# A change to a kernel

A Trainium2 kernel in raw Bass. Each change is traced through the code before it is run; then its result is given, and at the end why.

## The inputs

From the reference program:

~~~python
kernel_name = 'mk_adj_resnorm_d4_adj_r2_21c3e9'
~~~

The reference program's inputs, by name, type and shape:

~~~text
x: float32 [8192, 128]
adj: int32 [8192, 8192]
L0_gnn_a: float32 [256, 1]
L1_gnn_W_fc: float32 [128, 128]
L1_gnn_b_fc: float32 [128]
L1_gnn_w_att: float32 [256]
L1_gnn_b_att: float32 []
L2_gnn_W_w: float32 [128, 128]
L2_gnn_W_b: float32 [128]
L2_gnn_a: float32 [256, 1]
L3_gnn_W: float32 [128, 128]
L3_gnn_a: float32 [256, 1]
~~~

## The kernel

This version passes the check below. Parts that the changes do not touch are left out, as marked.

~~~python
from contextlib import ExitStack
import concourse.bass as bass
from concourse import mybir
P = 128
D = 128
TILES = 4
W = TILES * P
CHUNKS = 8
# ... lines 9 to 28 stand in the diff
OPENED = 2
COMPARED = 1
SQUASHED = TILES - COMPARED
STEEP = 100.0
SLOPE = [0.01, None, 0.2, 0.2]
# ... lines 34 to 37 left out
VC = D + 1
DL = D - 1
# ... lines 40 to 48 left out
class Chain:
    def __init__(self, engine, semaphore):
        self.engine, self.semaphore, self.at = engine, semaphore, 0
    def then(self, instruction):
        instruction.then_inc(self.semaphore, 1)
        self.at = self.at + 1
        self.engine.wait_ge(self.semaphore, self.at)
def gat4(nc, x, adj, a0, w1, b1, a1, w2, b2, a2, w3, a3, out):
    N = x.shape[0]
    NB = N // P
    S = NB // TILES
    PARTS = NB // PB
    NC = NB // 2
    EARLY = NB - TILES
    TAIL = [6, 6, 6, 9]
    with ExitStack() as ctx:
        def sb(name, shape, dt, stack=ctx):
            return stack.enter_context(nc.sbuf_tensor(name, shape, dt))
        def sem(name):
            return ctx.enter_context(nc.semaphore(name))
        X = sb("X", [P, NB, D], F32)
        mask = sb("mask", [P, SLOTS0, TILES * PCOLS], U8)
        ident = sb("ident", [P, P], F32)
        ones = sb("ones", [P, P], F32)
# ... lines 73 to 79 stand in the diff
        bdot = sb("bdot", [P, 2], F32)
        beta = sb("beta", [P, 1], F32)
        scores = sb("scores", [P, NB, 2], F32)
# ... lines 83 to 88 stand in the diff
        tpart = sb("tpart", [P, 1], F32)
        tdiag = sb("tdiag", [P, P], F32)
        tmax = sb("tmax", [P, 1], F32)
        sbias = sb("sbias", [P, 1], F32)
        ccols = [sb("ccol0", [P, NB], F32), sb("ccol1", [P, NB], F32)]
# ... lines 94 to 96 left out
        vcol = sb("vcol", [P, NB], F32)
        lcol = sb("lcol", [P, NB], F32)
# ... lines 99 to 102 left out
        flag = sb("flag", [P, TILES], F32)
        den = sb("den", [P, TILES], F32)
        rinv = sb("rinv", [P, TILES], F32)
        G = sb("G", [P, TILES, D], F32)
        Z = sb("Z", [P, TILES, D], F32)
# ... lines 108 to 115 left out
        aggr = sb("aggr", [P, W], F32)
# ... lines 117 to 119 left out
        with ExitStack() as stack:
# ... lines 121 to 125 left out
            y0_r = sb("y0_r", [P, PARTS * PS, 2, D], F32R, stack)
            y0_raw = sb("y0_raw", [P, PS, D], F32, stack)
# ... lines 128 to 131 left out
        with ExitStack() as stack:
            bits_r = sb("bits_r", [P, RING, 2, W], F32R, stack)
            y1_r = sb("y1_r", [P, NB, 2, D], F32R, stack)
            y1_raw = sb("y1_raw", [P, 2, TILES, D], F32, stack)
        full = sb("full", [P, RING, W], F32)
        split = sb("split", [P, RING, W], F32)
        y_full = sb("y_full", [P, NC, D], F32)
        y_split_r = sb("y_split_r", [P, NC, 2, D], F32R)
        split_hi = sb("split_hi", [P, RING, W], F32R)
        split_lo = sb("split_lo", [P, RING, W], F32R)
# ... lines 142 to 147 stand in the diff
        adj_loaded = [sem(f"adj_loaded{t}") for t in range(TILES)]
        mask_saved = [sem(f"mask_saved{m}") for m in range(PARTS)]
        mask_loaded = [sem(f"mask_loaded{m}") for m in range(PARTS)]
# ... lines 151 to 210 left out
        y0_made = sem("y0_made")
        y0_more = sem("y0_more")
# ... lines 213 to 219 stand in the diff
        w_made = sem("w_made")
        w_high_made = sem("w_high_made")
# ... lines 222 to 227 stand in the diff
        bias_kept = sem("bias_kept")
        dve_waited = sem("dve_waited")
        act_waited = sem("act_waited")
        pe_waited = sem("pe_waited")
# ... lines 232 to 237 left out
        def quads_of(l, m):
            part = mask[:, m % SLOTS0, :] if l == 0 or m < SLOTS0 else mask_b[:, m - SLOTS0, :]
            return part.rearrange("p (t c i b) -> p t c i b", t=TILES, c=QUADS, b=QB)
        turned = mask[:, :, :].rearrange("p m (t w) -> p m t w", t=TILES).bitcast(F32)
        bytes32 = bytes_in[:, :, :].bitcast(F32)
        def sumsT(slot):
            return ps[:, bass.ds(slot, 1), :].rearrange("p k i -> p (k i)")
        NAT = ps[:, 2:4, :].rearrange("p k (t e) -> p (k t) e", t=2)
# ... lines 246 to 254 left out
        HAS_S = (0, 2, 3)
        s_before = {l: sum(S for k in HAS_S if k < l) for l in range(LAYERS)}
        def w_sums(s):
# ... lines 258 to 263 stand in the diff
        def is_split0(k):
            return k % OCT >= F8
        def full0_of(m, k):
            return m * PF + k // OCT * F8 + k % OCT
        def full0_count(s, f):
            return s * PARTS * PF + f
        def split0_of(m, k):
            return m * PS + k // OCT * S8 + k % OCT - F8
        def split0_count(s, n):
            return s * PARTS * PS + n
        def fulls_of(j):
            return [OCT * (i // F8) + i % F8 for i in range(THIRDS[j], THIRDS[j + 1])]
        def split_count(l, s, c):
            return ((l - 2) * S + s) * NC + c
# ... lines 278 to 283 left out
        def early_w(l):
            return S + 2 * (l - 2)
# ... lines 286 to 289 left out
        def _(sp):
# ... lines 291 to 309 left out
            def superblock0(s, last):
                for m in range(PARTS):
# ... lines 312 to 317 left out
                    sp.sem_inc(sp_waited, 1)
# ... lines 319 to 323 left out
            def load_part(l, s, m):
                if l == 1 and isinstance(s, int):
                    if m < SLOTS0:
                        sp.wait_ge(mask_saved[m + SLOTS0], 16 * S)
                        sp.wait_ge(split0_made, split0_count(S - 1, PS * (m + SLOTS0 + 1)))
# ... lines 329 to 334 left out
                sp.sem_inc(sp_waited, 1)
# ... lines 336 to 344 left out
        def _(pool):
            nc.gpsimd.memset(ident[:, :], 0.0).then_inc(ident_zeroed, 1)
            nc.gpsimd.memset(power[:, :], -0.5).then_inc(ident_zeroed, 1)
            pool.wait_ge(ident_zeroed, 2)
            nc.gpsimd.affine_select(out=ident[:, :], in_=ident[:, :], compare_op=ALU.not_equal, fill=1.0, base=0,
                                    pattern=[[-1, P]], channel_multiplier=1).then_inc(ident_made, 1)
            pool.sem_inc(low0_made, SPLITS0)
            pool.sem_inc(low_made, RING)
            def norm(l, s):
                pool.wait_ge(moments_made, 2 * (l * S + s + 1))
# ... lines 355 to 361 stand in the diff
            def add_new(l, s):
                n = l * S + s
                pool.wait_ge(x_new, n + 1)
                if not (isinstance(n, int) and n == 0):
                    pool.wait_ge(x_added, n)
                nc.gpsimd.tensor_tensor(xsums[:, :, :], xsums[:, :, :], Xnew[:, :, :], ALU.add).then_inc(x_added, 1)
# ... lines 368 to 376 left out
            def low_values(l, q):
# ... lines 378 to 382 left out
                else:
                    b = slice(2 * q, 2 * q + 2)
                    nc.gpsimd.tensor_tensor(y_split_r[:, b, 1, :], y_split_raw[:, q % 2, :, :],
                                            y_split_r[:, b, 0, :].bitcast(F32), ALU.subtract).then_inc(y_made, 1)
            def low_weights0(s, n):
                pool.wait_ge(high0_made, split0_count(s, n + 1))
                nc.gpsimd.tensor_tensor(low0[:, n % HALVES0, :], split0[:, n % SPLITS0, :],
                                        high0[:, n % HALVES0, :].bitcast(F32), ALU.subtract).then_inc(low0_made, 1)
            def low_values0(m):
                pool.wait_ge(y0_high, m + 1)
                n = slice(PS * m, PS * (m + 1))
                nc.gpsimd.tensor_tensor(y0_r[:, n, 1, :], y0_raw[:, :, :], y0_r[:, n, 0, :].bitcast(F32),
                                        ALU.subtract).then_inc(y0_low, 1)
            def superblock0(s, first, last):
                for m in range(PARTS):
                    for j in range(PS):
# ... lines 399 to 406 stand in the diff
                            add_new(0, s - 1)
            def superblock(l, s, first):
                before = (l - 1, S - 1) if first else (l, s - 1)
                for c in range(NC):
                    low_weights(l, s, c)
                    if first and c % 2 == 1 and c // 2 + AHEAD < S:
                        low_values(l, c // 2 + AHEAD)
                    if c == (13 if first else 2 * CHUNKS - 1):
# ... lines 415 to 425 stand in the diff
            with pool.Fori(1, S - 1) as s:
                superblock0(s, False, False)
# ... lines 428 to 432 left out
            zero_sums(1)
            with pool.Fori(0, S - 1) as s:
# ... lines 435 to 441 stand in the diff
                    superblock(l, s, False)
            norm(LAYERS - 1, S - 1)
        @block.scalar
        def _(act):
            act.sem_inc(x_kept, 16)
            act.dma_start(arows[0][:, :, :].rearrange("p h k -> p (h k)"),
                          a0.rearrange("(a k) -> a k", a=1).broadcast_to([P, 2 * D])).then_inc(scores_loaded, 16)
            for l, a in ((1, a1), (2, a2), (3, a3)):
                with nc.allow_non_contiguous_dma(reason="256 numbers"):
# ... lines 451 to 453 left out
            for l, b in ((1, b1), (2, b2)):
                act.dma_start(bias_rows[l][:, :], b.rearrange("(a d) -> a d", a=1).broadcast_to([P, D]))\
                    .then_inc(consts_loaded, 16)
            with nc.allow_non_contiguous_dma(reason="128 numbers"):
                act.dma_start(bcol[:, :], b2.rearrange("(d a) -> d a", a=1)).then_inc(consts_loaded, 16)
            for l, w in ((1, w1), (2, w2), (3, w3)):
                act.dma_start(Wnat[l][:, 0:D], w[DL:D, :].broadcast_to([P, D])).then_inc(consts_loaded, 16)
# ... lines 461 to 468 left out
            def keep_piece(s, m, t):
                n = (s * PARTS + m) * TILES + t
                act.wait_ge(piece_turned, n + 1)
                if t == 0 and m >= SLOTS0:
                    act.wait_ge(split0_made, split0_count(s, PS * (m - SLOTS0 + 1)))
                    act.wait_ge(mask_saved[m - SLOTS0], 16 * (s + 1))
                elif t == 0 and not (isinstance(s, int) and s == 0):
                    act.wait_ge(split0_made, split0_count(s - 1, PS * (m + SLOTS0 + 1)))
                    act.wait_ge(mask_saved[m + SLOTS0], 16 * s)
                nc.scalar.activation(turned[:, m % SLOTS0, t, :], ps[:, 4 + t % 2, :], ACT.Copy)\
                    .then_inc(piece_kept, 1)
            def high_values(l, q):
# ... lines 481 to 483 left out
                for t in range(0 if l == 1 else 1, TILES, 1 if l == 1 else 2):
                    k = TILES * q + t
                    to = raw[:, q % 2, t if l == 1 else t // 2, :]
                    rows = Xnew[:, t, 0:DL] if l > 1 and q == S - 1 else X[:, k, 0:DL]
                    nc.scalar.activation(to[:, 0:DL], rows, ACT.Identity, scale=vcol[:, k:k + 1])
                v = vcol[:, TILES * q:TILES * (q + 1)]
                if l > 1:
                    v = v.rearrange("p (c b) -> p c b", b=2)[:, :, 1]
                nc.scalar.activation(raw[:, q % 2, :, DL], v, ACT.Copy).then_inc(y_raw_made, 1)
# ... lines 493 to 523 stand in the diff
                                            bias=lcol[:, k:k + 1])
            def raw_value0(m, j):
                if j == 0 and m:
                    act.wait_ge(y0_low, m)
                for i in range(SIXTHS[j], SIXTHS[j + 1]):
                    done = value0(m, OCT * (i // S8) + F8 + i % S8, y0_raw[:, i, 0:DL])
                if j == QUADS - 1:
                    q = slice(PS * m, PS * (m + 1))
                    v = vcol[:, :].rearrange("p (o b) -> p o b", b=OCT)
                    nc.scalar.activation(y0_raw[:, :, DL].rearrange("p (o b) -> p o b", b=S8),
                                         v[:, OCTS * m:OCTS * (m + 1), F8:OCT], ACT.Copy).then_inc(y0_kept, 1)
                    act.wait_ge(y0_kept, m + 1)
                    nc.scalar.activation(y0_r[:, q, 0, :], y0_raw[:, :, :], ACT.Copy).then_inc(y0_high, 1)
            def between(l):
# ... lines 538 to 543 left out
                act.wait_ge(exponents_made, l + 1)
                if l == 0:
                    nc.scalar.activation(ccols[0][:, :], ccols[0][:, :], ACT.Exp)
# ... lines 547 to 558 stand in the diff
                    v = vcol[:, :].rearrange("p (o b) -> p o b", b=OCT)
                    nc.scalar.activation(y0[:, :, DL].rearrange("p (o b) -> p o b", b=F8), v[:, :, 0:F8],
                                         ACT.Copy).then_inc(y0_tagged, 1)
# ... lines 562 to 565 left out
                    nc.scalar.activation(mean[:, :], mean_sums(0), ACT.Copy, scale=1.0 / N).then_inc(mean_kept, 1)
# ... lines 567 to 572 left out
            def lay_rows(l):
# ... lines 574 to 576 left out
                nc.scalar.activation(ps[:, 5, 0:2 * D], arows[l + 1][:, :, :].rearrange("p h k -> p (h k)"), ACT.Copy)\
                    .then_inc(arows_laid, 1)
            def join_exps(l, part):
                n = early_w(l) + part
                k = (slice(0, EARLY), slice(EARLY, NB))[part]
                if part == 0:
                    act.wait_ge(x_kept, 16 * l * S)
                    act.wait_ge(exponents_made, l + 1)
                else:
                    act.wait_ge(late_asked, l - 1)
                c = ccols[l % 2]
# ... lines 588 to 594 stand in the diff
                    act.wait_ge(exps_made, l + 1)
                else:
# ... lines 597 to 603 stand in the diff
                    act.wait_ge(split0_free, HALVES0 + split0_count(s + 1, 0))
                elif l == 1:
                    act.wait_ge(pair_free, RING + (s + 1) * NC)
                else:
                    act.wait_ge(split_free, RING + split_count(l, s + 1, 0))
                nc.scalar.activation(aggr[:, :], sumsT(s % 2), ACT.Copy).then_inc(aggr_kept, 1)
            def elu(s):
                act.wait_ge(elu_asked, s + 1)
                nc.scalar.activation(G[:, :, :], G[:, :, :], ACT.Exp).then_inc(elu_done, 1)
            def normalise(l, s):
                act.wait_ge(norm_ready, l * S + s + 1)
                if l < LAYERS - 1:
                    act.wait_ge(scored, (l + 1) * S + s)
                    if not (isinstance(s, int) and l * S + s == 0):
# ... lines 618 to 624 left out
                if l < LAYERS - 1:
                    act.dma_start(X[:, bass.ds(TILES * s, TILES), :], Xnew[:, :, :]).then_inc(x_kept, 16)
# ... lines 627 to 629 left out
            def high_weights0(s, m, j):
                n = PS * m + j
                act.wait_ge(split0_made, split0_count(s, n + 1))
                act.wait_ge(split0_free, split0_count(s, n + 1))
                nc.scalar.activation(high0[:, n % HALVES0, :], split0[:, n % SPLITS0, :], ACT.Copy)\
                    .then_inc(high0_made, 1)
            def superblock0(s, first, last):
                if first:
                    high_weights0(s, 0, 0)
                for m in range(PARTS):
                    end = m == PARTS - 1
                    def squash_next(t):
                        if m + 2 < PARTS or not last:
                            squash_piece(s if m + 2 < PARTS else s + 1, (m + 2) % PARTS, t)
                    if m == 0 and not first:
                        keep_sums(0, s - 1)
                    for t in range(TILES):
                        if t in (1, 3):
                            high_weights0(s, m, (t + 1) // 2)
                        if not end or not last:
                            keep_piece(s if not end else s + 1, (m + 1) % PARTS, t)
                        if first and not end:
                            if m == 0:
                                for k in fulls_of(t):
                                    done = value0(1, k, y0[:, full0_of(1, k), 0:DL])
                                done.then_inc(y0_more, 1)
# ... lines 656 to 672 stand in the diff
                keep_sums(l, s)
                if l == LAYERS - 1:
                    elu(s)
                normalise(l, s)
            def superblock(l, s, first, last):
                before = (l - 1, S - 1) if first else (l, s - 1)
                for c in range(NC):
                    if first and c == 0:
                        keep_sums(*before)
                    act.wait_ge(split_made, split_count(l, s, c + 1))
# ... lines 683 to 690 stand in the diff
                            lay_rows(l)
                    if last and l < LAYERS - 1 and c == NC - 2:
# ... lines 693 to 697 left out
                    if c == CHUNKS + 3 and before[0] == LAYERS - 1:
# ... lines 699 to 701 left out
                if last and l < LAYERS - 1:
# ... lines 703 to 720 left out
            act.wait_ge(x_kept, 16 * (LAYERS * S + 1))
        @block.tensor
        def _(pe):
            pe.sem_inc(full0_free, RING)
            pe.sem_inc(split0_free, HALVES0)
            pe.sem_inc(pair_free, RING)
# ... lines 727 to 743 left out
            def make_constants():
                pe.wait_ge(consts_loaded, 16 * 12)
                pe.wait_ge(mean_kept, 1)
                for l in (1, 2, 3):
                    pe.transpose(ps[:, 2, 0:P], Wl[l][:, :], ident[:, :]).then_inc(w_turned, 1)
# ... lines 749 to 759 left out
            def sum_input(k):
                pe.wait_ge(x_loaded[k], 16)
                for b in range(PB * k, PB * (k + 1)):
                    last = pe.matmul(mean_sums(0), ones[:, :], X[:, b, :], start=b == 0, stop=b == NB - 1)
# ... lines 764 to 772 stand in the diff
                                     w_diag[:, part, :, :].rearrange("p t i -> p (t i)"),
                                     start=part == 0, stop=part == 1)
                last.then_inc(w_spread, 1)
# ... lines 776 to 778 left out
            def between(l):
                if l == 0:
# ... lines 781 to 787 left out
                    spread_w(0, 0)
# ... lines 789 to 805 left out
            def superblock0(s, first, last):
                to = sumsT(s % 2)
                def low_pass(n, ends):
                    pe.wait_ge(low0_made, SPLITS0 + split0_count(s, n + 1))
                    pe.matmul(to, y0_r[:, n, 0, :], low0[:, n % HALVES0, :], start=False, stop=ends,
                              skip_group_check=True).then_inc(split0_free, 1)
                owed = None
                constants = make_constants() if first else None
                for m in range(PARTS):
# ... lines 815 to 822 left out
                    for c in range(CHUNKS):
                        opens, ends = m + c == 0, end and c == CHUNKS - 1
                        for b in range(2):
                            k = at0(c, b)
                            if is_split0(k):
# ... lines 828 to 831 left out
                                for part in range(2):
                                    pe.matmul(to, y0_r[:, n, part, :], high0[:, n % HALVES0, :], start=False,
                                              stop=False, skip_group_check=True)
                                owed = n
                            else:
                                f = full0_of(m, k)
                                pe.wait_ge(full0_made, full0_count(s, f + 1))
                                pe.matmul(to, y0[:, f, :], full0[:, f % RING, :], start=opens and b == 0, stop=False,
                                          skip_group_check=True).then_inc(full0_free, 1)
# ... lines 841 to 844 left out
                            next(constants, None)
                        if c < TILES and (not end or not last):
# ... lines 847 to 854 stand in the diff
                    pe.wait_ge(bias_kept, 1)
# ... lines 856 to 870 stand in the diff
                def low_pass(c):
                    pe.wait_ge(low_made, RING + split_count(l, s, c + 1))
                    pe.matmul(to, y_split_r[:, c, 0, :], split_lo[:, c % RING, :], start=False, stop=c == NC - 1,
                              skip_group_check=True).then_inc(split_free, 1)
                for c in range(NC):
                    if l > 1 and first and (c % CHUNKS == 0 or c == NC - 2):
                        pe.wait_ge(y_full_made, (l - 2) * (PARTS + 1) + c // CHUNKS + (2 if c == NC - 2 else 1))
                    if l == 1 and first and c % 2 == 0:
                        pe.wait_ge(y_made, y_count(l, c // 2 + 1))
                    opens, ends = c == 0, c == NC - 1
                    if l == 1:
                        pe.wait_ge(pair_made, s * NC + c + 1)
                        for b in range(2):
                            for part in range(2):
                                mm = pe.matmul(to, y1_r[:, 2 * c + b, part, :], bits_r[:, c % RING, b, :],
                                               start=opens and b + part == 0, stop=ends and b + part == 2,
                                               skip_group_check=True)
                        mm.then_inc(pair_free, 1)
                    else:
                        pe.wait_ge(full_made, split_count(l, s, c + 1))
                        pe.matmul(to, y_full[:, c, :], full[:, c % RING, :], start=opens, stop=False,
                                  skip_group_check=True).then_inc(full_free, 1)
# ... lines 893 to 895 left out
                            pe.wait_ge(y_made, y_count(l, c // 2 + 1))
                        high = split_hi[:, c % RING, :]
# ... lines 898 to 905 stand in the diff
                        spread_tparts(l + 1, early_max(l + 1))
                    if c == JOIN and first and l > 1:
# ... lines 908 to 910 left out
                if l > 1:
                    low_pass(NC - 1)
                if first and l > 1:
                    make_mean(l)
                if last and l < LAYERS - 1:
                    spread_w(l + 1, 0)
            pe.sem_inc(full_free, RING)
            pe.sem_inc(split_free, RING)
# ... lines 919 to 933 left out
        def _(dve):
            chain = Chain(dve, vec_step)
# ... lines 936 to 939 left out
            def compare_piece(s, m, t):
                g = s * PARTS + m
                dve.wait_ge(adj_loaded[t], 16 * (g + 1))
                if not (isinstance(g, int) and g == 0):
                    dve.wait_ge(piece_turned, (g - 1) * TILES + t + 1)
                nc.vector.tensor_scalar(bytes_in[:, t, :], adj_in[:, t, :], 0.0, None, ALU.is_gt)\
                    .then_inc(piece_first if isinstance(g, int) and g == 0 else piece_compared, 1)
            def score_rows(l, s, t, rows, which=None):
                if t == 0 and not (isinstance(s, int) and s == 0 and l == 0):
# ... lines 949 to 951 left out
                for h in which or ((0, 1) if l in HAS_S else (1,)):
                    last = nc.vector.scalar_tensor_tensor(
                        (G, Z)[h][:, t, :], rows, 1.0, arows_of(l, h), ALU.mult, ALU.mult,
                        accum_out=scores[:, bass.ds(TILES * s + t, 1), h])
# ... lines 956 to 964 stand in the diff
                for t in range(TILES):
                    score_rows(0, s, t, X[:, TILES * s + t, :], (1,))
            def score_s(s, t):
                n = nc.vector.scalar_tensor_tensor(
                    G[:, t, :], X[:, bass.ds(TILES * s + t, 1), :].rearrange("p a d -> p (a d)"), 1.0,
                    arows[0][:, 0, :], ALU.mult, ALU.mult, accum_out=scores[:, bass.ds(TILES * s + t, 1), 0])
                if t == TILES - 1:
                    n.then_inc(s_scored, 1)
                    dve.wait_ge(s_scored, s + 1)
                    nc.vector.tensor_scalar(wcol[:, bass.ds(TILES * s, TILES)], scores[:, bass.ds(TILES * s, TILES), 0],
                                            tmax[:, 0:1], CAP / (1.0 - SLOPE[0]), ALU.add, ALU.min)\
                        .then_inc(w_asked, 1)
            def make_constants():
                step = Chain(dve, const_step)
                dve.wait_ge(consts_loaded, 16 * 12)
                nc.vector.tensor_scalar(bcols[:, :], ones[:, :], bcol[:, 0:1], None, ALU.mult).then_inc(fills_made, 1)
                for l in (1, 2, 3):
                    step.then(nc.vector.tensor_tensor(Wnat[l][:, 0:D], Wl[l][:, :], Wnat[l][:, 0:D], ALU.subtract))
                    nc.vector.tensor_copy(Wnat[l][:, D:VC], ident[:, DL:D]).then_inc(wnat_made, 1)
                for l in bias_rows:
                    nc.vector.scalar_tensor_tensor(Wnat[l][:, 0:D], bias_rows[l][:, :], ident[:, DL:D],
                                                   Wnat[l][:, 0:D], ALU.mult, ALU.add).then_inc(wnat_made, 1)
# ... lines 987 to 1003 left out
            def between(l):
# ... lines 1005 to 1023 left out
                if l == 0:
# ... lines 1025 to 1031 left out
                    nc.vector.tensor_tensor(
                        fulls, fulls,
                        vcol[:, k].rearrange("p (q b a) -> p q b a", b=OCT, a=1)[:, :, 0:F8, :]
                        .broadcast_to([P, OCTS, F8, DL]), ALU.mult).then_inc(y0_made, 1)
# ... lines 1036 to 1043 left out
            def ask_max(l, part):
                k = (slice(0, EARLY), slice(EARLY, NB))[part]
                dve.wait_ge(scored, l * S + S - 1 + part)
# ... lines 1047 to 1049 left out
            def join_exponents(l, part):
                k = (slice(0, EARLY), slice(EARLY, NB))[part]
                top = (tmax, tlast)[part]
                dve.wait_ge(tparts_spread, (early_max, late_max)[part](l))
# ... lines 1054 to 1067 left out
                nc.vector.tensor_scalar(vcol[:, k], scores[:, k, 1], base[:, 0:1], KAPPA[l], ALU.subtract, ALU.subtract)\
                    .then_inc(late_asked if part else exponents_made, 1)
            def full_values(m):
# ... lines 1071 to 1074 left out
                nc.vector.tensor_tensor(y_full[:, c, 0:DL],
                                        X[:, :, :].rearrange("p (c b) d -> p c b d", b=2)[:, c, 0, 0:DL],
                                        v.broadcast_to([P, n, DL]), ALU.mult).then_inc(y_full_made, 1)
            def last_values(l):
# ... lines 1079 to 1081 left out
                nc.vector.tensor_tensor(y_full[:, NC - 2:NC, 0:DL],
                                        Xnew[:, :, :].rearrange("p (c b) d -> p c b d", b=2)[:, :, 0, 0:DL],
                                        v.broadcast_to([P, 2, DL]), ALU.mult).then_inc(y_full_made, 1)
# ... lines 1085 to 1091 left out
            def step(l, s, slot, m, c):
                if l == 1:
                    dve.wait_ge(pair_free, s * NC + CHUNKS * m + c + 1)
                for b in range(2):
# ... lines 1096 to 1109 left out
                    elif b == 0:
                        if l == 2 and isinstance(s, int) and s == 0 and CHUNKS * m + c < RING:
                            dve.wait_ge(pair_free, RING + (S - 1) * NC + 3 * CHUNKS + c // 2 + 1)
                        dve.wait_ge(full_free, split_count(l, s, CHUNKS * m) + c + 1)
                        to, made = full[:, c % RING, :], full_made
                    else:
                        if l == 2 and isinstance(s, int) and s == 0 and CHUNKS * m + c < RING:
                            dve.wait_ge(pair_free, RING + (S - 1) * NC + 3 * CHUNKS + RING // 2 + c // 2 + 1)
                        dve.wait_ge(low_made, split_count(l, s, CHUNKS * m) + c + 1)
                        to, made = split[:, c % RING, :], split_made
                    bits = quads_of(l, m)[:, :, bass.ds(k // QB, 1), :, k % QB].rearrange("p t c i -> p t (c i)")
# ... lines 1121 to 1123 left out
                    else:
                        rows = ps[:, 6 + slot, :]
                        done = nc.vector.scalar_tensor_tensor(
                            weights, rows.rearrange("p (t i) -> p t i", t=TILES),
                            ccols[l % 2][:, bass.ds(PB * m + k, 1)], bits, ALU.max, ALU.mult)
                    if made:
                        done.then_inc(made, 1)
# ... lines 1131 to 1140 stand in the diff
                dve.wait_ge(scored, (l + 1) * S + (s if l < LAYERS - 1 else 0))
                if l == LAYERS - 1:
                    dve.wait_ge(x_new, l * S + s)
                for t in range(TILES):
                    if l < LAYERS - 1:
                        g = nc.vector.scalar_tensor_tensor(G[:, t, :], mean_of(l), flag[:, t:t + 1],
                                                           X[:, bass.ds(TILES * s + t, 1), :].rearrange("p a d -> p (a d)"),
                                                           ALU.mult, ALU.add)
                    else:
                        g = nc.vector.tensor_scalar(G[:, t, :], mean_of(l), flag[:, t:t + 1], None, ALU.mult)
# ... lines 1151 to 1158 stand in the diff
                if l == LAYERS - 1:
                    nc.vector.tensor_scalar(G[:, :, :], Z[:, :, :], 0.0, None, ALU.min).then_inc(elu_asked, 1)
                    chain.then(nc.vector.tensor_scalar(Z[:, :, :], Z[:, :, :], 0.0, None, ALU.max))
                    yield
                    dve.wait_ge(elu_done, s + 1)
                    chain.then(nc.vector.scalar_tensor_tensor(Z[:, :, :], G[:, :, :], -1.0, Z[:, :, :],
                                                              ALU.add, ALU.add))
                    yield
                    chain.then(nc.vector.tensor_tensor(Z[:, :, :], Z[:, :, :], old, ALU.add))
                    yield
                for t in range(TILES):
                    b = nc.vector.bn_stats(stats[:, t, :], Z[:, t, :])
                chain.then(b)
                yield
                dve.sem_inc(dve_waited, 1)
# ... lines 1174 to 1176 left out
                nc.vector.tensor_scalar(spread[:, :], mv[:, :, 1], EPS, None, ALU.add).then_inc(moments_made, 1)
                nc.vector.tensor_scalar(minus[:, :], mv[:, :, 0], -1.0, None, ALU.mult).then_inc(moments_made, 1)
            def superblock(l, s, slot, first, last, base):
# ... lines 1180 to 1184 left out
                for m in range(PARTS):
# ... lines 1186 to 1188 left out
                    if l != 1 and m == 0:
                        dve.wait_ge(w_spread, w_count(l, s) + 1)
# ... lines 1191 to 1270 left out
~~~

## The check

Each version is built for the chip and then run in the instruction-level simulator with its race detector on. The run must end, and the outputs must be finite and agree with the reference within bounds. A version can fail by a data race, a semaphore race, a deadlock, NaN or inf, wrong values, a read of memory that it has not written, or a refusal by the build. The simulator fills memory that was never written with NaN and refuses most reads of bytes that still belong to an earlier tile.

## Change 1, to the kernel above

~~~diff
--- before.py
+++ after.py
@@ -9,20 +9,20 @@
 PB = 2 * CHUNKS
 PCOLS = PB * P
 RING = 8
-SPLITS0 = 6
-HALVES0 = 3
+SPLITS0 = 4
+HALVES0 = 2
 SLOTS0 = 2
 OCT = 8
-F8 = 5
-ORDER0 = [0, 1, 5, 2, 3, 6, 4, 7]
+F8 = 6
+ORDER0 = [0, 1, 2, 6, 3, 4, 5, 7]
 QB = 4
 QUADS = PB // QB
 OCTS = PB // OCT
 S8 = OCT - F8
 PF = OCTS * F8
 PS = OCTS * S8
-THIRDS = [0, 3, 6, 8, 10]
-SIXTHS = [0, 2, 4, 5, 6]
+THIRDS = [0, 3, 6, 9, 12]
+SIXTHS = [0, 1, 2, 3, 4]
 LAYERS = 4
 AHEAD = 1
 JOIN = 26
@@ -73,7 +73,7 @@
         Wl = {1: sb("W1", [P, D], F32), 2: sb("W2", [P, D], F32), 3: sb("W3", [P, D], F32)}
         acol = {l: sb(f"acol{l}", [P, 2], F32) for l in (1, 2, 3)}
         arows = {l: sb(f"arows{l}", [P, 2, D], F32) for l in (1, 2, 3)}
-        Wnat = {l: sb(f"Wnat{l}", [P, VC], F32) for l in range(LAYERS)}
+        Wnat = {l: sb(f"Wnat{l}", [P, VC], F32) for l in range(1, LAYERS)}
         bias_rows = {1: sb("bias1", [P, D], F32), 2: sb("bias2", [P, D], F32)}
         bcol = sb("bcol", [P, 1], F32)
         half = sb("half", [P, 1], F32)
@@ -83,6 +83,7 @@
         tcol = sb("tcol", [P, NB], F32)
         wcol = sb("wcol", [P, NB], F32)
         w_diag = sb("w_diag", [P, 2, TILES, P], F32R)
+        w_rows = sb("w_rows", [P, W], F32)
         w_high = sb("w_high", [P, NB], F32R)
         w_low = sb("w_low", [P, NB], F32)
         ones_r = sb("ones_r", [P, P], F32R)
@@ -142,6 +143,7 @@
         y_split_raw = sb("y_split_raw", [P, 2, 2, D], F32)
         ps = ctx.enter_context(nc.psum_tensor("ps", [P, 8, 512], F32))
         scratch = nc.dram_tensor("mask_scratch", (S, PARTS, P, TILES * PCOLS), U8, kind="Internal").ap()
+        w_line = nc.dram_tensor("w_line", (W,), F32, kind="Internal").ap()
         x_loaded = [sem(f"x_loaded{k}") for k in range(4)]
         consts_loaded = sem("consts_loaded")
         scores_loaded = sem("scores_loaded")
@@ -213,7 +215,6 @@
         y0_kept = sem("y0_kept")
         y0_high = sem("y0_high")
         y0_low = sem("y0_low")
-        wnat0_made = sem("wnat0_made")
         y_made = sem("y_made")
         s_scored = sem("s_scored")
         w_asked = sem("w_asked")
@@ -222,6 +223,8 @@
         w_low_made = sem("w_low_made")
         ones_cast = sem("ones_cast")
         diag_made = sem("diag_made")
+        w_lined = sem("w_lined")
+        w_laid = sem("w_laid")
         w_spread = sem("w_spread")
         vec_step = sem("vec_step")
         const_step = sem("const_step")
@@ -258,6 +261,8 @@
             return ps[:, bass.ds(6 + s % 2, 1), :].rearrange("p a i -> p (a i)")
         def w_count(l, s):
             return s_before[l] + s
+        def line_count(l, s):
+            return HAS_S.index(l) * (S - 1) + s
         def at0(c, b):
             n = 2 * c + b
             return OCT * (n // OCT) + ORDER0[n % OCT]
@@ -355,7 +360,8 @@
                 nc.gpsimd.tensor_tensor(rstd[:, :], spread[:, :], power[:, :], ALU.pow).then_inc(rstd_made, 1)
                 pool.wait_ge(rstd_made, l * S + s + 1)
                 nc.gpsimd.tensor_tensor(shift[:, :], minus[:, :], rstd[:, :], ALU.mult).then_inc(norm_ready, 1)
-            def low_w(n, columns):
+            def low_w(n):
+                columns = slice(0, TILES)
                 pool.wait_ge(w_high_made, n + 1)
                 nc.gpsimd.tensor_tensor(w_low[:, columns], wcol[:, columns], w_high[:, columns].bitcast(F32),
                                         ALU.subtract).then_inc(w_low_made, 1)
@@ -399,8 +405,6 @@
                         if first and j == PS - 1 and m + 1 < PARTS:
                             low_values0(m + 1)
                         low_weights0(s, PS * m + j)
-                        if m == 0 and j == PS - 1 and not last:
-                            low_w(s + 1, bass.ds(TILES * (s + 1), TILES))
                         if m == 1 and j == PS - 1 and not first:
                             norm(0, s - 1)
                         if m == 2 and j == 1 and not first:
@@ -415,11 +419,9 @@
                         norm(*before)
                     if c == 3 * CHUNKS and before[0] < LAYERS - 1:
                         add_new(*before)
-                    if first and c == NC - 3:
-                        low_w(early_w(l) + 1, slice(EARLY, NB))
                 if first and l < LAYERS - 1:
                     zero_sums(l)
-            low_w(0, slice(0, TILES))
+            low_w(0)
             zero_sums(0)
             low_values0(0)
             superblock0(0, True, False)
@@ -435,7 +437,7 @@
                 norm(1, s)
                 add_new(1, s)
             for l in (2, 3):
-                low_w(early_w(l), slice(0, EARLY))
+                low_w(HAS_S.index(l))
                 low_values(l, 0)
                 superblock(l, 0, True)
                 with pool.Fori(1, S) as s:
@@ -493,31 +495,42 @@
                 act.wait_ge(y_raw_made, y_count(l, q + 1))
                 to = y1_r[:, TILES * q:TILES * (q + 1), 0, :] if l == 1 else y_split_r[:, 2 * q:2 * q + 2, 0, :]
                 nc.scalar.activation(to, raw[:, q % 2, :, :], ACT.Copy).then_inc(y_high_made, 1)
-            def high_diag(l, s):
-                n = w_count(l, s)
+            def exp_w(s):
+                w = wcol[:, bass.ds(TILES * s, TILES)]
+                act.wait_ge(w_asked, s + 1)
+                act.sem_inc(act_waited, 1)
+                nc.scalar.activation(w, w, ACT.Exp, scale=1.0 - SLOPE[0]).then_inc(w_made, 1)
+                act.wait_ge(w_made, s + 1)
+            def line_w(l, s):
+                if l > 1:
+                    act.wait_ge(w_made, early_w(l) + (1 if isinstance(s, int) else 2))
+                with nc.allow_non_contiguous_dma(reason="512 numbers"):
+                    act.dma_start(w_line.rearrange("(t p) -> p t", p=P), wcol[:, bass.ds(TILES * s, TILES)])\
+                        .then_inc(w_lined, 16)
+            def lay_w(l, s):
+                n = line_count(l, s)
+                act.wait_ge(w_lined, 16 * n)
+                act.sem_inc(act_waited, 1)
+                act.wait_ge(w_spread, w_count(l, s))
+                act.dma_start(w_rows[:, :], w_line.rearrange("(a w) -> a w", a=1).broadcast_to([P, W])).then_inc(w_laid, 16)
+            def copy_w(l, s):
+                act.wait_ge(w_laid, 16 * line_count(l, s))
+                act.sem_inc(act_waited, 1)
+                nc.scalar.activation(w_sums(s), w_rows[:, :], ACT.Copy).then_inc(w_spread, 1)
+            def high_diag(l):
                 if l == 0:
-                    w = wcol[:, bass.ds(TILES * s, TILES)]
-                    act.wait_ge(w_asked, s + 1)
-                    act.sem_inc(act_waited, 1)
-                    nc.scalar.activation(w, w, ACT.Exp, scale=1.0 - SLOPE[l]).then_inc(w_made, 1)
-                    act.wait_ge(w_made, s + 1)
-                    nc.scalar.activation(w_high[:, bass.ds(TILES * s, TILES)], w, ACT.Copy).then_inc(w_high_made, 1)
-                if not (isinstance(n, int) and n == 0):
-                    act.wait_ge(w_spread, n)
-                act.sem_inc(act_waited, 1)
+                    exp_w(0)
+                    nc.scalar.activation(w_high[:, 0:TILES], wcol[:, 0:TILES], ACT.Copy).then_inc(w_high_made, 1)
                 for t in range(TILES):
-                    nc.scalar.activation(w_diag[:, 0, t, :], ident[:, :], ACT.Identity,
-                                         scale=wcol[:, bass.ds(TILES * s + t, 1)])
-            def low_diag(l, s):
-                act.wait_ge(w_low_made, s + 1 if l == 0 else early_w(l) + (1 if isinstance(s, int) else 2))
-                act.sem_inc(act_waited, 1)
+                    nc.scalar.activation(w_diag[:, 0, t, :], ident[:, :], ACT.Identity, scale=wcol[:, t:t + 1])
+            def low_diag(l):
+                act.wait_ge(w_low_made, HAS_S.index(l) + 1)
                 for t in range(TILES):
-                    last = nc.scalar.activation(w_diag[:, 1, t, :], ident[:, :], ACT.Identity,
-                                                scale=w_low[:, bass.ds(TILES * s + t, 1)])
+                    last = nc.scalar.activation(w_diag[:, 1, t, :], ident[:, :], ACT.Identity, scale=w_low[:, t:t + 1])
                 last.then_inc(diag_made, 1)
-            def make_diag(l, s):
-                high_diag(l, s)
-                low_diag(l, s)
+            def make_diag(l):
+                high_diag(l)
+                low_diag(l)
             def value0(m, k, to):
                 k = PB * m + k
                 return nc.scalar.activation(to, X[:, k, 0:DL], ACT.Identity, scale=vcol[:, k:k + 1],
@@ -547,12 +560,12 @@
                 nc.scalar.activation(vcol[:, :], vcol[:, :], ACT.Exp).then_inc(exps_made, 1)
                 act.wait_ge(exps_made, l + 1)
                 if l in HAS_S:
-                    high_diag(l, 0)
+                    high_diag(l)
                 if l == 0:
                     for t in range(OPENED):
                         keep_piece(0, 0, t)
                 if l in HAS_S:
-                    low_diag(l, 0)
+                    low_diag(l)
                 if l == 0:
                     for t in range(OPENED, TILES):
                         keep_piece(0, 0, t)
@@ -588,7 +601,8 @@
                 nc.scalar.activation(c[:, k], c[:, k], ACT.Exp)
                 nc.scalar.activation(wcol[:, k], wcol[:, k], ACT.Exp, scale=1.0 - SLOPE[l]).then_inc(w_made, 1)
                 act.wait_ge(w_made, n + 1)
-                nc.scalar.activation(w_high[:, k], wcol[:, k], ACT.Copy).then_inc(w_high_made, 1)
+                if part == 0:
+                    nc.scalar.activation(w_high[:, 0:TILES], wcol[:, 0:TILES], ACT.Copy).then_inc(w_high_made, 1)
                 done = nc.scalar.activation(vcol[:, k], vcol[:, k], ACT.Exp)
                 if part == 0:
                     done.then_inc(exps_made, 1)
@@ -597,7 +611,7 @@
                     done.then_inc(late_made, 1)
                     act.wait_ge(late_made, l - 1)
             def join_values(l):
-                make_diag(l, 0)
+                make_diag(l)
                 high_values(l, 0)
             def keep_sums(l, s):
                 if l == 0:
@@ -656,17 +670,18 @@
                             raw_value0(m + 1, t)
                         if t == 1:
                             squash_next(1)
+                    squash_next(2)
                     high_weights0(s, m, 3)
-                    squash_next(2)
-                    high_weights0(s, m, 4)
                     squash_next(3)
-                    high_weights0(s, m, 5)
                     if m == 0 and not last:
-                        high_diag(0, s + 1)
+                        exp_w(s + 1)
+                        line_w(0, s + 1)
+                    if m == 1 and not last:
+                        lay_w(0, s + 1)
+                    if m == 2 and not last:
+                        copy_w(0, s + 1)
                     if not end or not last:
                         high_weights0(s if not end else s + 1, (m + 1) % PARTS, 0)
-                    if m == 0 and not last:
-                        low_diag(0, s + 1)
                     if m == 1 and not first:
                         normalise(0, s - 1)
             def tail(l, s):
@@ -683,8 +698,8 @@
                     act.wait_ge(split_free, split_count(l, s, c + 1))
                     nc.scalar.activation(split_hi[:, c % RING, :], split[:, c % RING, :], ACT.Copy)\
                         .then_inc(high_made, 1)
-                    if c == 3 and not last:
-                        make_diag(l, s + 1)
+                    if not last and c in (3, 10, 18):
+                        {3: line_w, 10: lay_w, 18: copy_w}[c](l, s + 1)
                     if first and c == NC - 5:
                         join_exps(l, 1)
                         if l < LAYERS - 1:
@@ -764,9 +779,9 @@
                 if k == PARTS - 1:
                     last.then_inc(mean_summed, 1)
             def spread_w(l, s):
-                n = w_count(l, s)
+                n = HAS_S.index(l)
                 pe.wait_ge(diag_made, n + 1)
-                if isinstance(n, int) and n == 0:
+                if n == 0:
                     pe.wait_ge(ones_cast, 1)
                 for part in range(2):
                     last = pe.matmul(w_sums(s), ones_r[:, :],
@@ -847,8 +862,6 @@
                             turn_piece(s if not end else s + 1, (m + 1) % PARTS, c)
                         if m == 0 and c == 1 and not first:
                             natural_sums(0, s - 1)
-                        if m == 2 and c == 5 and not last:
-                            spread_w(0, s + 1)
                 low_pass(owed, True)
                 if first:
                     pe.wait_ge(arows_kept, 3)
@@ -856,15 +869,18 @@
             def natural_sums(l, s):
                 pe.wait_ge(aggr_kept, l * S + s + 1)
                 if l == 0 and isinstance(s, int) and s == 0:
-                    pe.wait_ge(wnat0_made, 1)
+                    pe.sem_inc(pe_waited, 1)
                 elif l == 0:
                     pe.sem_inc(pe_waited, 1)
                     pe.wait_ge(sums_read, s)
                 else:
                     pe.wait_ge(sums_read, l * S + s)
                 for t in range(TILES):
-                    last = pe.matmul(NAT[:, t, 0:VC], aggr[:, t * P:(t + 1) * P], Wnat[l][:, :],
-                                     start=t % 2 == 0, stop=True, skip_group_check=True)
+                    if l == 0:
+                        last = pe.transpose(NAT[:, t, 0:D], aggr[:, t * P:(t + 1) * P], ident[:, :])
+                    else:
+                        last = pe.matmul(NAT[:, t, 0:VC], aggr[:, t * P:(t + 1) * P], Wnat[l][:, :],
+                                         start=t % 2 == 0, stop=True, skip_group_check=True)
                 last.then_inc(rows_summed, 1)
             def superblock(l, s, first, last):
                 to = sumsT(s % 2)
@@ -898,8 +914,6 @@
                         pe.wait_ge(high_made, split_count(l, s, c + 1))
                         pe.matmul(to, y_split_r[:, c, 0, :], high, start=False, stop=False, skip_group_check=True)
                         pe.matmul(to, y_split_r[:, c, 1, :], high, start=False, stop=False, skip_group_check=True)
-                    if l > 1 and c == 6 and not last:
-                        spread_w(l, s + 1)
                     if c == 1 and (l > 1 or not first):
                         natural_sums(*((l - 1, S - 1) if first else (l, s - 1)))
                     if c == JOIN and last and l < LAYERS - 1:
@@ -956,9 +970,6 @@
                 if t == TILES - 1:
                     last.then_inc(scored, 1)
             dve.wait_ge(ident_made, 1)
-            nc.vector.memset(Wnat[0][:, DL:D], 0.0)
-            nc.vector.tensor_copy(Wnat[0][:, 0:DL], ident[:, 0:DL])
-            nc.vector.tensor_copy(Wnat[0][:, D:VC], ident[:, DL:D]).then_inc(wnat0_made, 1)
             dve.wait_ge(scores_loaded, 16)
             for s in range(S):
                 dve.wait_ge(x_loaded[4 * s // S], 16)
@@ -1131,10 +1142,10 @@
             def tail(l, s, slot, base):
                 chain.at = base
                 old = X[:, bass.ds(TILES * s, TILES), :]
-                got = NAT
+                got, features, weight = NAT, D if l else DL, D if l else DL
                 dve.wait_ge(rows_summed, l * S + s + 1)
-                chain.then(nc.vector.tensor_scalar(flag[:, :], got[:, :, D], 0.0, None, ALU.is_equal))
-                chain.then(nc.vector.tensor_tensor(den[:, :], got[:, :, D], flag[:, :], ALU.add))
+                chain.then(nc.vector.tensor_scalar(flag[:, :], got[:, :, weight], 0.0, None, ALU.is_equal))
+                chain.then(nc.vector.tensor_tensor(den[:, :], got[:, :, weight], flag[:, :], ALU.add))
                 chain.then(nc.vector.reciprocal(rinv[:, :], den[:, :]))
                 yield
                 dve.wait_ge(mean_summed if l else mean_kept, l + 1)
@@ -1151,8 +1162,10 @@
                 chain.then(g)
                 yield
                 for t in range(TILES):
-                    z = nc.vector.scalar_tensor_tensor(Z[:, t, :], got[:, t, 0:D], rinv[:, t:t + 1], G[:, t, :],
-                                                       ALU.mult, ALU.add)
+                    z = nc.vector.scalar_tensor_tensor(Z[:, t, 0:features], got[:, t, 0:features], rinv[:, t:t + 1],
+                                                       G[:, t, 0:features], ALU.mult, ALU.add)
+                if l == 0:
+                    z = nc.vector.tensor_copy(Z[:, :, DL], G[:, :, DL])
                 z.then_inc(sums_read, 1)
                 dve.wait_ge(sums_read, l * S + s + 1)
                 yield
~~~

### Trace

1. The hunks in order.
 - Constants: SPLITS0 6→4, HALVES0 3→2, F8 5→6, new ORDER0, THIRDS and SIXTHS. They touch `y0`, `y0_r`, `y0_raw`, `full0`, `split0`, `high0` and `low0`.
 - `Wnat[0]` and `wnat0_made` go. `w_rows` (SBUF, 2048 bytes per partition), `w_line` (DRAM), `w_lined`, `w_laid` and `line_count` come.
 - Pool: `low_w` covers columns 0:4 only, and its calls inside the superblocks go.
 - ACT: `exp_w`, `line_w`, `lay_w` and `copy_w` replace the per-superblock diagonals. The diagonals stay for s = 0. `join_exps` and the order in `superblock0` change.
 - PE: `spread_w` runs for s = 0 only. Layer 0 `natural_sums` becomes a transpose.
 - DVE: the `Wnat[0]` setup goes. `tail` gets `features` and `weight`.

2. Constants. OCTS = 2, S8 = 2, PF = 12, PS = 4. THIRDS ends at 12 and SIXTHS at 4. `raw_value0` visits k = 6, 7, 14, 15; `fulls_of` gives 0-2, 3-5, 8-10, 11-13. ORDER0 visits the full blocks ascending, so f rises in order, and the splits 6, 7 give n = 0, 1. With PARTS = 4 (`x_loaded` has four entries), 48 fulls divide by RING 8 and 16 splits by 4 and by 2, so slots repeat per superblock. The indices hold.

3. Does ACT issue every split block? j = 0 comes first, j = 1 and 2 at t = 1 and 3 through `(t + 1) // 2`, j = 3 from the explicit call, and j = 0 of the next part at the end. Four per part, equal to PS.

4. Can two halves reuse a slot too early? `act.wait_ge(split0_free, split0_count(s, n + 1))` with the preset 2 means blocks up to n-2 are freed before `high0[n % 2]` is rewritten. `low0` follows `high0_made` and inherits this. DVE's wait for `split0` is left out, but its preset is SPLITS0 on `low0_made`, which moves with the constant.

5. Can two halves deadlock? PE meets split 0 in chunk 1, split 1 in chunk 3, split 2 in chunk 5, split 3 in chunk 7, and carries a low pass as `owed`. ACT order is keep 0, high 1, keep 1, keep 2, high 2, keep 3, high 3. High 2 needs one release: low pass 0, due by the next split in chunk 3, whose input high 1 is already issued. Keep 2 needs the turn in chunk 2, which is earlier. High 3 needs low pass 1, due by chunk 5, fed by high 1. The next part's high 0 needs low pass 2, due by chunk 7, fed by high 2. No cycle. The lines around `owed` (828-831) are left out.

6. `exp_w(s + 1)` in part 0 waits `w_asked` at s+2, where `high_diag` waited before. The DVE line placing `score_s` is left out. If PE stops at part 1's first split, 12 + 3 freed plus 8 lets DVE run to 23 fulls, nearly all of part 1, so a placement in part 0 is safe.

7. New DMA path: who writes each byte? `exp_w` ends with `act.wait_ge(w_made, s + 1)`, so wcol is final before `line_w`. For layers 2 and 3, s = 1 waits early_w + 1 (columns 4-7 are in the early slice); later s waits for part 1 too, joined at c = NC - 5 of the first superblock. `lay_w` waits `w_lined` at 16·n. Layer 0 has s = 1..15 (with S = 16), counts 1..15; layer 2 gives 16..30; layer 3 gives 31..45. One DMA per count matches, and only one is in flight per semaphore, so the full 16s that the Trainium skill's DMA page asks for are waited.

8. Is `w_line` overwritten while being read? `copy_w` waits `w_laid` on the same queue before the next `line_w`. Is `w_rows` overwritten during a copy? `lay_w` waits `w_spread` at w_count(l, s): for (0, 2) that is 2, the PE spread plus copy 1. For (2, 1) it is 17, the 16 of layer 0 plus PE's spread. Both close.

9. `w_spread` now has two incrementing engines. PE's increment for layer 2 follows `diag_made`, which ACT raises after copy (0, 15). ACT's copy (2, 1) follows `lay_w`, which waited for 17. The increments are totally ordered, so no wait is met by the wrong one.

10. Bank conflict: `copy_w(s + 1)` writes bank 6 + (s+1)%2, which DVE read for s-1. In layer 0 it comes after `high_weights0(s, 2, 3)`, which waited `split0_made` for block 12 of superblock s; DVE's queue is strict FIFO, so the s-1 reads lie behind it. In layers 2 and 3 c = 18 waits `split_made` for block 19. Meanwhile DVE reads the other bank. The former spread wrote this bank earlier (c = 6), so later users already had to spare it. ACT writing fp32 to PSUM is legal by the Trainium skill's PSUM page.

11. Values: `w_line[t·128 + p] = wcol[p, t]`, and the broadcast puts it in column t·128 + p of every partition, the same row that ones times the diagonal gave.

12. Remaining diagonals. `w_high_made` reaches 1, 2, 3, matching `low_w(index)`; `w_low_made` and `diag_made` match too. The removed wait on `w_spread` guarded `w_diag`; ACT's `lay_w` (0, 1) and (2, 1) have waited past PE's reads before the next layer's diagonal.

13. wcol rewritten for the next layer: DVE's join comes after it waited `w_spread` for s = 15, which follows the line, lay and copy of that superblock. Closed.

14. Layer 0 natural sums: y0 has weight v in column DL, so aggr has 128 rows, and the transpose writes `NAT[:, t, 0:128]` with weight at DL. `tail` reads only 0:DL and DL. Column DL of Z was 0·rinv + G; `tensor_copy` gives G. Nothing reads column 128 in layer 0. `ident` was needed by earlier turns. `sums_read` rides on the last DVE instruction, after the PSUM reads.

15. Aliasing of the first stack with layer 1's `bits_r`, `y1_r` and `y1_raw`: sizes shift, but layer 1's exponents need all layer 1 scores, the last of which follow layer 0's last PE pass. Space: persistent growth is 2048 - 516 bytes. The first stack changes by +4096, -8192, -1024, plus shrinking `split0`, `high0` and `low0`. The total cannot be formed.

16. Weighing: the riskiest new access is ACT's `copy_w` into the bank DVE read a superblock before, closed by the `split0_made` or `split_made` wait before it. The unseen place of `score_s` is the residual doubt. The forecast is that the version passes.

Verdict before the run: it passes the check (chance of passing: 80 in 100).

### Result

The version passed the check. It also gave the right result on a Trainium2 chip.

## Why change 1 passed

A near version deadlocked:

~~~text
DeadlockException: Deadlock detected!
simulate(): machine quiescent with 18 timeline(s) still parked — deadlock:
  core 0 I-11311: parked on SemWait { wait: SyncWait { sync_type: semaphore, id: 148, ant_name: Some("low_made"), wait_mode: sem_ge_imm, wait_value: Some(13), wait_reg: None }, receive_overhead_ns: 7 }
  core 0 I-2147: parked on SemWait { wait: SyncWait { sync_type: semaphore, id: 186, ant_name: Some("w_made"), wait_mode: sem_ge_imm, wait_value: Some(18), wait_reg: None }, receive_overhead_ns: 4 }
[cut]
~~~

From that version to this one:

~~~diff
--- before.py
+++ after.py
@@ -144,5 +144,5 @@
         ps = ctx.enter_context(nc.psum_tensor("ps", [P, 8, 512], F32))
         scratch = nc.dram_tensor("mask_scratch", (S, PARTS, P, TILES * PCOLS), U8, kind="Internal").ap()
-        w_line = nc.dram_tensor("w_line", (2, W), F32, kind="Internal").ap()
+        w_line = nc.dram_tensor("w_line", (W,), F32, kind="Internal").ap()
         x_loaded = [sem(f"x_loaded{k}") for k in range(4)]
         consts_loaded = sem("consts_loaded")
@@ -503,12 +503,8 @@
                 act.wait_ge(w_made, s + 1)
             def line_w(l, s):
-                n = line_count(l, s)
-                if not (isinstance(n, int) and n <= 2):
-                    act.wait_ge(w_laid, 16 * (n - 2))
                 if l > 1:
-                    act.sem_inc(act_waited, 1)
-                    act.wait_ge(w_made, early_w(l) + (2 if isinstance(s, int) else 1))
+                    act.wait_ge(w_made, early_w(l) + (1 if isinstance(s, int) else 2))
                 with nc.allow_non_contiguous_dma(reason="512 numbers"):
-                    act.dma_start(w_line[s % 2].rearrange("(t p) -> p t", p=P), wcol[:, bass.ds(TILES * s, TILES)])\
+                    act.dma_start(w_line.rearrange("(t p) -> p t", p=P), wcol[:, bass.ds(TILES * s, TILES)])\
                         .then_inc(w_lined, 16)
             def lay_w(l, s):
@@ -517,5 +513,5 @@
                 act.sem_inc(act_waited, 1)
                 act.wait_ge(w_spread, w_count(l, s))
-                act.dma_start(w_rows[:, :], w_line[bass.ds(s % 2, 1)].broadcast_to([P, W])).then_inc(w_laid, 16)
+                act.dma_start(w_rows[:, :], w_line.rearrange("(a w) -> a w", a=1).broadcast_to([P, W])).then_inc(w_laid, 16)
             def copy_w(l, s):
                 act.wait_ge(w_laid, 16 * line_count(l, s))
~~~

`line_w(2, 1)` could most easily have broken. ACT calls it in its own program at `c == 3` of layer 2's first superblock, while part 1 of the weights is joined by the same program only at `c == NC - 5`, in `join_exps(l, 1)`. The passing line waits `early_w(l) + (1 if isinstance(s, int) else 2)`. With S = 16, `early_w(2)` is 16: layer 0 raises `w_made` to 16, part 0 makes it 17 and part 1 makes it 18. For s = 1 the wait is 17, already met, and columns 4 to 7 lie in the early slice.

The near version had 1 and 2 swapped. The message shows `w_made` awaited at 18, exactly 16 + 2, which only ACT's own later `join_exps(l, 1)` can supply. ACT waits for itself. The `low_made` wait at 13 is a follower: RING 8 plus four low blocks gives 12, and the fifth needs a `high_made` that ACT never issues. Likely it is DVE or PE; the message does not name the engine.

The deciding rule, that an engine cannot pass a wait which only a later instruction of its own program satisfies, comes from the code and the message. The dropped `w_laid` wait in `line_w` is covered by `copy_w`, which waits `w_laid` before the next `line_w` on ACT.

The trace in hindsight. Step 7 decided it: it gives "s = 1 waits early_w + 1" and places part 1 at c = NC - 5, the two facts that the near version's hang turns on, though it used them for data order and did not spell out that 18 at c = 3 would hang. Step 8 closed the single `w_line` with the right wait. The message's 18 = S + 2 bears out step 7's "with S = 16". Step 6 left the place of `score_s` open, step 4 DVE's `split0` wait, step 5 the lines around `owed`, and step 15 the space total; the pass settles these for the simulator, and the chip run gave the right result.

To carry over. When a wait is added inside one engine's program on a semaphore that the same engine raises later, count its value at that point for the first trip and for the loop trips separately, and check which arm of an `isinstance(s, int)` choice each takes.
